# A change to a kernel

A Trainium2 kernel in raw Bass. Each change is traced through the code before it is run; then its result is given, and at the end why.

## The inputs

The reference program's inputs, by name, type and shape:

~~~text
x: float32 [2, 2048, 512]
ctx_1024: float32 [2, 154, 512]
itok_BxS2_4_31999: int32 [2, 154]
ctxb_2048x64: float32 [2, 154, 64]
mask_BxS2_ik0: int32 [2, 154]
L0_xattn_A: float32 [64, 64]
L0_xattn_Bmat: float32 [512, 64]
L0_xattn_Cmat: float32 [64, 512]
L0_xattn_W_in: float32 [512, 512]
L0_xattn_b_in: float32 [512]
L0_xattn_W_qkv: float32 [1536, 512]
L0_xattn_b_qkv: float32 [1536]
L0_xattn_W_o: float32 [512, 512]
L0_xattn_b_o: float32 [512]
L0_xattn_W_prog: float32 [512, 64]
L0_xattn_b_prog: float32 [512]
L0_xattn_g1: float32 [512]
L0_xattn_beta1: float32 [512]
L0_xattn_g2: float32 [512]
L0_xattn_beta2: float32 [512]
L1_xattn_Wq: float32 [512, 1024]
L1_xattn_bq: float32 [1024]
L1_xattn_Wk: float32 [512, 1024]
L1_xattn_bk: float32 [1024]
L1_xattn_Wv: float32 [512, 1024]
L1_xattn_bv: float32 [1024]
L1_xattn_Wo: float32 [1024, 512]
L1_xattn_bo: float32 [512]
L1_xattn_gamma: float32 [512]
L1_xattn_beta: float32 [512]
~~~

## The kernel

This version passes the check below. Parts that the changes do not touch are left out, as marked.

~~~python
from collections import Counter
from contextlib import ExitStack
import concourse.bass as bass
from concourse import mybir
F32 = mybir.dt.float32
F32R = mybir.dt.float32r
I32 = mybir.dt.int32
ALU = mybir.AluOpType
ACT = mybir.ActivationFunctionType
AX_X = mybir.AxisListType.X
P = 128
D = 512
KC = D // P
BATCH, SEQ = 2, 2048
TOKENS = BATCH * SEQ
BLOCK = 512
TILES = BLOCK // P
NBLK = TOKENS // BLOCK
BLK_PER_BATCH = SEQ // BLOCK
SLOTS = 2 * TILES
KEYS = 154
MAIN = P
REM = KEYS - MAIN
GAP = 32
CW = 2 * MAIN + 2 * GAP
HD = 64
PAIRW = 2 * KEYS
SECOND = MAIN + GAP
PW = SECOND + KEYS
STATE = 64
EPS = 1e-5
SCALE = 1.0 / 8.0
MASKED = 3.0e38
NO_KEY = 2.0e38
CHUNK = 16
CHUNKS = SEQ // CHUNK
ROUNDS = 2
SETTLED = 2.0 ** -18
def load_row(row):
    return row.rearrange("(a n) -> a n", a=1).broadcast_to([P, row.shape[0]])
PREV, CUR, NEXT = -1, 0, 1
TURN, AHEAD, VALUES, LOW_X, LOW_CAT, FILL, DRAIN, REFILL, STORE = range(9)
TAIL = (
    dict(ON=(0, DRAIN), OT=(1, REFILL), OL=(2, LOW_CAT), WO=(3, FILL), RD=(4, TURN), RN=(6, DRAIN), ST=(6, STORE),
         YT=(7, REFILL), YL=(8, LOW_CAT), U=(9, FILL)),
    dict(ON=(0, DRAIN), OT=(1, REFILL), OL=(2, LOW_CAT), WO=(3, FILL), RD=(4, LOW_X), RN=(5, DRAIN), ST=(7, STORE)),
)
HEAD = (
    dict(LD=((0, STORE), (0, STORE), (2, STORE), (6, STORE)),
         LN=((0, STORE), (1, STORE), (5, STORE), (8, STORE)),
         BI=((2, STORE), (4, STORE), (7, STORE), (10, STORE)),
         XT=((1, FILL), (3, FILL), (6, FILL), (9, FILL)),
         XL=((2, LOW_X), (4, LOW_X), (8, LOW_X), (10, LOW_X)),
         Q=((10, FILL), (12, FILL), (13, FILL), (16, FILL))),
    dict(LD=((0, STORE), (0, STORE), (0, STORE), (7, STORE)),
         HS=((0, TURN), (1, TURN), (2, TURN), (4, TURN)),
         SS=((4, FILL), (7, FILL), (8, FILL), (10, FILL)),
         XT=((5, FILL), (7, FILL), (8, FILL), (12, FILL)),
         BI=((5, DRAIN), (7, DRAIN), (9, DRAIN), (12, DRAIN)),
         XL=((6, LOW_X), (8, LOW_X), (9, LOW_X), (13, LOW_X)),
         Q=((13, FILL), (17, FILL), (22, FILL), (25, FILL), (29, FILL), (32, FILL), (34, FILL), (36, FILL))),
)
OF_TILE = ("RD", "RN", "ST")
def places(layer):
    pairs = KC if layer == 0 else 2 * KC
    steps = TILES * pairs
    put = [(g - 2, AHEAD, "S", g) for g in range(steps)] + [(g, TURN, "PT", g) for g in range(steps)]
    put += [(g + 1, VALUES, "PV", g) for g in range(steps)]
    for o in range(steps // KC):
        for kind, (step, phase) in TAIL[layer].items():
            if kind not in OF_TILE or layer == 0:
                put.append((KC * (o + 1) + step, phase, kind, o))
            elif o % 2:
                put.append((KC * (o + 1) + step, phase, kind, o // 2))
    for kind, at in HEAD[layer].items():
        put += [(step - steps, phase, kind, j) for j, (step, phase) in enumerate(at)]
    return steps, put
class Plan:
    def __init__(self, steps, put):
        self.steps, self.put = steps, sorted(put, key=lambda x: (x[0], x[1]))
    def start(self):
        early = [(kind, NEXT, idx) for step, _, kind, idx in self.put if step < 0]
        return sorted(early, key=lambda x: ("LD", "HS", "LN").index(x[0]) if x[0] in ("LD", "HS", "LN") else 3)
    def items(self, first=False, last=False):
        at = []
        for rel in (PREV, CUR, NEXT):
            if (rel == PREV and first) or (rel == NEXT and last):
                continue
            for step, phase, kind, idx in self.put:
                here = step + rel * self.steps
                if 0 <= here < self.steps:
                    at.append((here, phase, kind, rel, idx))
        return [(kind, rel, idx) for _, _, kind, rel, idx in sorted(at, key=lambda x: (x[0], x[1]))]
    def end(self):
        return [(kind, CUR, idx) for step, _, kind, idx in self.put if step >= self.steps]
ALSO = {"SS": ("T", "drained"), "XT": ("T",), "OT": ("T",), "YT": ("T",),
        "XL": ("split", "drained"), "OL": ("split", "drained"), "YL": ("split", "drained"),
        "Q": ("G",), "U": ("G", "cat_read"), "WO": ("cat_read",)}
def counted(items, par):
    n = Counter()
    for kind, rel, idx in items:
        n[kind] += 1
        n.update(ALSO.get(kind, ()))
        if kind in ("LD", "ST"):
            n[kind, TILES * ((par + rel) % 2) + idx] += 1
    return n
class Item:
    def __init__(self, kind, blk, par, idx, seen, per=None, trip=0):
        self.kind, self.blk, self.par, self.idx = kind, blk, par, idx
        self.seen, self.per, self.trip = Counter(seen), per or {}, trip
    def done(self, x):
        return self.seen[x] + (self.per[x] * self.trip if self.per.get(x) else 0)
    def side(self, x):
        assert self.per.get(x, 0) % 2 == 0
        return self.seen[x] % 2
    @property
    def batch(self):
        return self.blk // BLK_PER_BATCH
    @property
    def tile(self):
        return self.blk * TILES + self.idx
    @property
    def slot(self):
        return TILES * self.par + self.idx
def walk(eng, plan):
    base = Counter()
    def straight(some, n, par):
        for kind, rel, idx in some:
            yield Item(kind, n + rel, (par + rel) % 2, idx, base)
            base.update(counted([(kind, rel, idx)], par))
    yield from straight(plan.start(), -1, 1)
    yield from straight(plan.items(first=True), 0, 0)
    body = plan.items()
    trips = (NBLK - 2) // 2
    per = counted(body, 1) + counted(body, 0)
    with eng.Fori(0, trips, 1) as i:
        seen = Counter(base)
        for half in range(2):
            n, par = 2 * i + (1 + half), (1 + half) % 2
            for kind, rel, idx in body:
                yield Item(kind, n + rel, (par + rel) % 2, idx, seen, per, i)
                seen.update(counted([(kind, rel, idx)], par))
    for x in per:
        base[x] += per[x] * trips
    yield from straight(plan.items(last=True), NBLK - 1, (NBLK - 1) % 2)
    yield from straight(plan.end(), NBLK - 1, (NBLK - 1) % 2)
def after(eng, sem, value):
    if isinstance(value, int) and value <= 0:
        return
    eng.wait_ge(sem, value)
class Chain:
    def __init__(self, eng, sem):
        self.eng, self.sem, self.n = eng, sem, 0
    def then(self, ins):
        self.n += 1
        ins.then_inc(self.sem, 1)
        self.eng.wait_ge(self.sem, self.n)
def product(nc, out, stationary, moving, start, stop):
    (sh, sl), (mh, ml) = stationary, moving
    nc.tensor.matmul(out, sh, mh, start=start, stop=False)
    nc.tensor.matmul(out, sh, ml, start=False, stop=False)
    return nc.tensor.matmul(out, sl, mh, start=False, stop=stop)
def build(nc, a, y_dram):
    scratch = nc.dram_tensor("x1_dram", (TOKENS, D), F32, kind="Internal").ap()
    with ExitStack() as ctx:
        sb, sem = makers(nc, ctx)
        keep = dict(
            ident=sb("ident", [P, P], F32),
            hu=sb("hu", [P, BATCH, 1 + SEQ], F32),
            aa=sb("aa", [P, STATE], F32),
            cc=sb("cc", [P, D], F32),
            room=sb("room", [P, 3, KC * 2 * D], F32),
            room_in=sem("room_in"),
            bank=[ctx.enter_context(nc.psum_tensor(f"bank{i}", [P, 512], F32)) for i in range(8)],
        )
        with ExitStack() as c0:
            sb0, _ = makers(nc, c0)
            l0 = attention_tensors(sb0, "0", KC)
            l0 |= dict(
                wu=[sb0(f"wu_{x}", [P, KC, P], F32R) for x in ("high", "low")],
                ubias=sb0("ubias", [P, 1], F32),
                mod=sb0("mod", [P, BATCH, D], F32),
            )
            with ExitStack() as cp:
                prepare_layer0(nc, cp, sem, a, keep, l0)
            with ExitStack() as cw:
                run_layer(nc, cw, sem, 0, keep, l0, a["x"], scratch,
                          [a[w].rearrange("(k p) n -> p k n", p=P) for w in ("Wk", "Wv", "Wo")])
        with ExitStack() as c1:
            sb1, _ = makers(nc, c1)
            l1 = attention_tensors(sb1, "1", 2 * KC)
            l1 |= dict(
                mask=sb1("mask", [P, BATCH, 2, KEYS], F32),
                gamma=sb1("gamma", [P, D], F32),
                beta=sb1("beta", [P, D], F32),
            )
            with ExitStack() as cs:
                scan_and_prepare_layer1(nc, cs, sem, a, keep, l1)
            with ExitStack() as cw:
                run_layer(nc, cw, sem, 1, keep, l1, scratch, y_dram)
def makers(nc, ctx):
    sb = lambda name, shape, dt: ctx.enter_context(nc.sbuf_tensor(name, shape, dt))
    sem = lambda name: ctx.enter_context(nc.semaphore(name))
    return sb, sem
def attention_tensors(sb, tag, pairs):
    width = pairs * P
    return dict(
        pairs=pairs,
        wq=[sb(f"wq{tag}_{x}", [P, KC, width], F32R) for x in ("high", "low")],
        wo=[sb(f"wo{tag}_{x}", [P, pairs, D], F32R) for x in ("high", "low")],
        nbq=sb(f"nbq{tag}", [P, pairs], F32),
        kbd=sb(f"kbd{tag}", [P, BATCH, pairs, PAIRW], F32),
        vm=sb(f"vm{tag}", [P, BATCH, width], F32),
        vr=sb(f"vr{tag}", [P, BATCH, pairs, P], F32),
        bo=sb(f"bo{tag}", [P, D], F32),
    )
def evacuate_keys(nc, bank, l, u, bias):
    for e, (main, rem) in enumerate(((0, MAIN), (KEYS + REM, KEYS))):
        rows = slice(HD * e, HD * e + HD)
        nc.scalar.activation(l["kbd"][rows, :, u, main:main + MAIN],
                             bank[rows, 0:2 * MAIN].rearrange("p (b k) -> p b k", b=BATCH),
                             ACT.Identity, bias=bias[rows])
        last = nc.scalar.activation(l["kbd"][rows, :, u, rem:rem + REM],
                                    bank[rows, 2 * MAIN:CW].rearrange("p (b k) -> p b k", b=BATCH)[:, :, 0:REM],
                                    ACT.Identity, bias=bias[rows])
    return last
def evacuate_values(nc, bank, l, group, col):
    if group < BATCH:
        return nc.scalar.activation(l["vm"][:, group, col:col + D], bank[:], ACT.Copy)
    first = col // P
    for b in range(BATCH):
        for e in range(2):
            src = bank[GAP * b:GAP * b + REM, :].rearrange("p (u e d) -> p u e d", e=2, d=HD)[:, :, e, :]
            last = nc.scalar.activation(l["vr"][GAP * e:GAP * e + REM, b, first:first + D // P,
                                                HD * e:HD * e + HD], src, ACT.Copy)
    return last
def context_columns(group):
    return slice(group * MAIN, group * MAIN + (MAIN if group < BATCH else 2 * GAP))
def context_transposes(nc, bank, src, group, ident):
    w = MAIN if group < BATCH else 2 * GAP
    for k in range(KC):
        last = nc.tensor.transpose(bank[:, w * k:w * k + w], src[0:w, group, P * k:P * k + P], ident[0:w, 0:w])
    return last
def split_weight(nc, dve, l_pair, src, done):
    high, low = l_pair
    nc.vector.tensor_copy(high, src).then_inc(done[0], 1)
    done[1] += 1
    dve.wait_ge(done[0], done[1])
    nc.vector.tensor_tensor(low, src, high.bitcast(F32), ALU.subtract).then_inc(done[0], 1)
    done[1] += 1
def prepare_layer0(nc, ctx, sem, a, keep, l0):
    sb, _ = makers(nc, ctx)
    bank, ident = keep["bank"], keep["ident"]
    NQKV = 3 * KC
    nat = keep["room"][:, 0:2, :].rearrange("p a (r n) -> p (a r) n", n=D)
    g1, b1 = sb("g1_row", [P, D], F32), sb("beta1_row", [P, D], F32)
    wt = sb("wt", [P, 4, KC, D], F32)
    product_out = sb("product_out", [P, D], F32)
    vbo = sb("values_bias_through_wo", [P, D], F32)
    wb = sb("wb", [P, NQKV], F32)
    bqkv = sb("bqkv_col", [P, NQKV], F32)
# ... lines 262 to 289 left out
    SMALL = 16 * 14
    block = ctx.enter_context(nc.Block())
    @block.sync
    def _(sp):
        sp.wait_ge(padded, 1)
        for b in range(BATCH):
            sp.dma_start(cx[:, b, :], a["ctx"][b, 0:MAIN, :]).then_inc(ctx_in, 16)
            sp.dma_start(cx[GAP * b:GAP * b + REM, 2, :], a["ctx"][b, MAIN:KEYS, :]).then_inc(ctx_in, 16)
        sp.dma_start(g1[:], load_row(a["g1"])).then_inc(row_in, 16)
        sp.dma_start(b1[:], load_row(a["beta1"])).then_inc(row_in, 16)
        wqkv = a["W_qkv"].rearrange("(m r p) n -> m p r n", p=P, r=KC)
        for m in (1, 2, 0):
            sp.dma_start(nat[:, KC * m:KC * m + KC, :], wqkv[m]).then_inc(w_in[m], 16)
        sp.dma_start(nat[:, NQKV:, :], a["W_o"].rearrange("(r p) n -> p r n", p=P)).then_inc(w_in[3], 16)
# ... lines 304 to 483 left out
def scan_and_prepare_layer1(nc, ctx, sem, a, keep, l1):
    sb, _ = makers(nc, ctx)
    bank, ident, hu, aa = keep["bank"], keep["ident"], keep["hu"], keep["aa"]
    U = l1["pairs"]
    W = U * P
# ... lines 489 to 507 left out
    SMALL = 16 * (4 + 7)
    SCAN_STEPS = ROUNDS * CHUNK
    JOB_BANKS = 5
    FIRST_JOB = 4
    def jobs_after(step):
        if step is None:
            return range((SCAN_STEPS - FIRST_JOB + 1) // 2, len(jobs))
        n, odd = divmod(step - FIRST_JOB, 2)
        return [n] if n >= 0 and not odd and n < len(jobs) else []
    before = hu[:, :, 0:SEQ].rearrange("p b (c s) -> p b c s", s=CHUNK)
# ... lines 518 to 536 left out
    def _(pool):
        nc.gpsimd.memset(cx[0:2 * GAP, 2, :], 0.0).then_inc(padded, 1)
        nc.gpsimd.memset(ones[:], 1.0).then_inc(consts, 1)
        nc.gpsimd.memset(l1["kbd"][:], 0.0).then_inc(zeroed, 1)
        nc.gpsimd.memset(l1["vr"][:], 0.0).then_inc(zeroed, 1)
    @block.tensor
    def _(pe):
        def scan_step(t, s):
            for b in range(BATCH):
                pe.wait_ge(h_ready, BATCH * s + b + 1)
                nc.tensor.matmul(bank[b][0:STATE, 0:CHUNKS], aa[:], before[:, b, :, bass.ds(t, 1)],
                                 start=True, stop=True).then_inc(z_ready, 1)
# ... lines 549 to 590 left out
        def scan_step(t, s):
            for b in range(BATCH):
                act.wait_ge(z_ready, BATCH * s + b + 1)
                nc.scalar.activation(state[0:STATE, b, :, bass.ds(t, 1)], bank[b][0:STATE, 0:CHUNKS].unsqueeze(2),
                                     ACT.Silu).then_inc(h_ready, 1)
# ... lines 596 to 657 left out
def run_layer(nc, ctx, sem, layer, keep, l, src_dram, dst_dram, next_weights=()):
    sb, _ = makers(nc, ctx)
    name = lambda x: f"{x}_l{layer}"
    U = l["pairs"]
# ... lines 662 to 686 left out
    S, PT, O, T, G, W = keep["bank"][0:2], keep["bank"][2], keep["bank"][3], keep["bank"][4:6], keep["bank"][6], keep["bank"][7]
# ... lines 688 to 704 left out
    def _(sp):
        for it in walk(sp, plan):
            if it.kind == "LD":
                if layer == 0:
                    after(sp, s["out_ready"], it.done("RN"))
                else:
                    after(sp, slot_out[it.slot], 16 * it.done(("ST", it.slot)))
                sp.dma_start(ring[:, it.slot, :], src_dram[rows(it), :]).then_inc(slot_in[it.slot], 16)
                if next_weights and isinstance(it.blk, int) and it.blk == 1 and it.idx < 3:
                    sp.dma_start(keep["room"][:, it.idx, :].rearrange("p (k n) -> p k n", n=next_weights[it.idx].shape[2]), next_weights[it.idx]).then_inc(keep["room_in"], 16)
            elif it.kind == "ST":
                sp.wait_ge(s["out_ready"], it.done("ST") + 1)
                if layer == 0:
                    sp.dma_start(dst_dram[rows(it), :], out[:, it.idx % 2, :]).then_inc(slot_out[it.idx % 2], 16)
# ... lines 719 to 723 left out
    def _(pe):
        def transposes(it, chunk):
            after(pe, s["T_drained"], it.done("T") - 1)
            for k in range(KC):
                last = nc.tensor.transpose(T[it.side("T")][:, P * k:P * k + P], chunk(k), ident[:])
            last.then_inc(s[it.kind + "_filled"], 1)
        for it in walk(pe, plan):
            if it.kind == "SS":
                pe.wait_ge(s["hs_ready"], it.done("SS") + 1)
                after(pe, s["T_drained"], it.done("T") - 1)
                nc.tensor.matmul(T[it.side("T")][:], hs[:, it.idx, :], cc[:], start=True, stop=True).then_inc(
                    s["SS_filled"], 1)
            elif it.kind == "XT":
                if layer == 0:
                    pe.wait_ge(s["tile_normed"], it.done("XT") + 1)
                    transposes(it, lambda k: xn[:, it.idx % 2, P * k:P * k + P])
                else:
# ... lines 741 to 765 left out
            elif it.kind == "PV":
# ... lines 767 to 769 left out
                if first:
                    after(pe, s["heads_ready"], it.done("ON"))
                nc.tensor.matmul(O[:, col:col + P], pt[:, side, 2 * P:3 * P],
                                 vr[:, bass.ds(it.batch * (U * P) + u * P, P)], start=first, stop=False)
# ... lines 774 to 777 left out
                last.then_inc(s["pv_done"], 1)
            elif it.kind == "OT":
                pe.wait_ge(s["heads_ready"], it.done("ON"))
                transposes(it, lambda k: heads[:, P * k:P * k + P])
            elif it.kind == "WO":
                part = it.idx % 2 if layer else 0
                pe.wait_ge(s["T_drained"], it.done("drained"))
                if part == 0:
                    tile = it.done("WO") if layer == 0 else it.blk * TILES + it.idx // 2
                    after(pe, s["W_drained"], tile)
                for k in range(KC):
                    last = product(nc, W[:], [x[:, k, :] for x in cat], [w[:, KC * part + k, :] for w in l["wo"]],
                                   start=(k == 0 and part == 0), stop=(k == KC - 1 and (part == 1 or layer == 0)))
                last.then_inc(s["cat_used"], 1)
            elif it.kind == "YT":
                pe.wait_ge(s["out_normed"], it.done("YT") + 1)
                transposes(it, lambda k: yn[:, P * k:P * k + P])
            elif it.kind == "U":
# ... lines 796 to 802 left out
    def _(act):
        bank_T = [t[:].rearrange("p (k c) -> p k c", k=KC) for t in T]
        act.wait_ge(s["pads"], 4)
        for it in walk(act, plan):
            if it.kind in ("XT", "OT", "YT"):
                act.wait_ge(s[it.kind + "_filled"], it.done(it.kind) + 1)
                if it.kind == "XT":
                    after(act, s["G_filled"], it.done("Q"))
                    dst = xt[0][:, :, P * it.idx:P * it.idx + P]
# ... lines 812 to 834 left out
    def _(dve):
        bank_T = [t[:].rearrange("p (k c) -> p k c", k=KC) for t in T]
        def statistics(which, x, step, count, ready):
            nc.vector.bn_stats(stats[:, which, :], x).then_inc(step, 1)
            dve.wait_ge(step, count + 1)
            dve.sem_inc(s["passed_dve"], 1)
            nc.vector.bn_aggr(mv[:, which, :], stats[:, which, :]).then_inc(ready, 1)
        for it in walk(dve, plan):
            if it.kind == "LN":
                dve.wait_ge(slot_in[it.slot], 16 * it.done(("LD", it.slot)))
                after(dve, s["tile_normed"], it.done("LN") - 1)
                statistics(it.idx % 2, ring[:, it.slot, :], s["tile_step"], it.done("LN"), s["tile_stats"])
            elif it.kind == "SS":
                dve.wait_ge(slot_in[it.slot], 16 * it.done(("LD", it.slot)))
                dve.wait_ge(s["SS_filled"], it.done("SS") + 1)
                nc.vector.tensor_tensor(ring[:, it.slot, :], T[it.side("T")][:], ring[:, it.slot, :], ALU.add).then_inc(s["T_drained"], 1)
            elif it.kind in ("XL", "OL", "YL"):
                dve.wait_ge(s["T_high"], it.done("split") + 1)
                high, low = ([x[:, :, P * it.idx:P * it.idx + P] for x in xt] if it.kind == "XL" else [x[:] for x in cat])
                nc.vector.tensor_tensor(low, bank_T[it.side("drained")], high.bitcast(F32), ALU.subtract).then_inc(s["T_drained"], 1)
            elif it.kind == "S":
# ... lines 856 to 873 left out
            elif it.kind == "PT":
                dve.wait_ge(s["pt_filled"], it.done("PT") + 1)
                after(dve, s["pv_done"], it.done("PT") - 1)
                nc.vector.tensor_copy(pt[:, it.idx % 2, :], PT[:, 0:3 * P]).then_inc(s["pt_drained"], 1)
            elif it.kind == "ON":
                dve.wait_ge(s["pv_done"], KC * (it.done("ON") + 1))
                nc.vector.reciprocal(inv[:], sums[:, it.idx % 2, :]).then_inc(s["inverses"], 1)
                dve.wait_ge(s["inverses"], it.done("ON") + 1)
                nc.vector.tensor_tensor(heads[:].rearrange("p (h d) -> p h d", d=HD), O[:].rearrange("p (h d) -> p h d", d=HD),
                                        inv[:].unsqueeze(2).to_broadcast([P, 2 * KC, HD]), ALU.mult).then_inc(s["heads_ready"], 1)
            elif it.kind == "RD":
                tile, x = it.done("RD"), ring[:, it.slot, :]
                dve.wait_ge(s["cat_used"], it.done("cat_read"))
                dve.wait_ge(s["bias_added"], tile + 1)
                nc.vector.tensor_tensor(x, W[:], x, ALU.add).then_inc(s["W_drained"], 1)
            elif it.kind == "RN":
                tile, x = it.done("RN"), ring[:, it.slot, :]
                dve.wait_ge(s["W_drained"], tile + 1)
                after(dve, s["out_normed"], tile)
                statistics(2, x, s["out_step"], tile, s["out_stats"])
    @block.gpsimd
    def _(pool):
# ... lines 896 to 899 left out
        def normalised(which, out, x, step, count, done):
# ... lines 901 to 908 left out
            if layer == 0:
                after(pool, *((s["YT_filled"], it.done("RN")) if which == 2 else (s["XT_filled"], it.done("LN") - 1)))
            pool.sem_inc(s["passed_pool"], 1)
            nc.gpsimd.tensor_scalar(out, x, rstd[:, which, 1:2], rstd[:, which, 0:1], ALU.mult, ALU.add).then_inc(done, 1)
        for it in walk(pool, plan):
# ... lines 914 to 921 left out
            elif it.kind == "HS":
                after(pool, s["SS_filled"], it.done("SS"))
                nc.gpsimd.tensor_copy(hs[:, it.idx, :], hu_flat[:, hu_cols(it)]).then_inc(s["hs_ready"], 1)
            elif it.kind == "RN":
                tile, x = it.done("RN"), ring[:, it.slot, :]
                pool.wait_ge(s["out_stats"], tile + 1)
                normalised(2, yn[:] if layer == 0 else x, x, s["out_rstd"], tile, s["out_normed"])
# ... lines 929 to 938 left out
_INS = {
# ... lines 940 to 947 left out
def kernel(**inputs):
# ... lines 949 to 954 left out
    for short, name in _INS.items():
# ... lines 956 to 959 left out
        args[short] = nc.dram_tensor(f"in_{short}_dram", x.shape, _mybir.dt.from_np(x.dtype), kind="ExternalInput").ap()
    y = nc.dram_tensor("y_dram", (TOKENS, D), _mybir.dt.float32, kind="ExternalOutput").ap()
# ... lines 962 to 965 left out
~~~

## The check

Each version is built for the chip and then run in the instruction-level simulator with its race detector on. The run must end, and the outputs must be finite and agree with the reference within bounds. A version can fail by a data race, a semaphore race, a deadlock, NaN or inf, wrong values, a read of memory that it has not written, or a refusal by the build. The simulator fills memory that was never written with NaN and refuses most reads of bytes that still belong to an earlier tile.

## Change 1, to the kernel above

~~~diff
--- before.py
+++ after.py
@@ -41,9 +41,9 @@
 PREV, CUR, NEXT = -1, 0, 1
 TURN, AHEAD, VALUES, LOW_X, LOW_CAT, FILL, DRAIN, REFILL, STORE = range(9)
 TAIL = (
-    dict(ON=(0, DRAIN), OT=(1, REFILL), OL=(2, LOW_CAT), WO=(3, FILL), RD=(4, TURN), RN=(6, DRAIN), ST=(6, STORE),
-         YT=(7, REFILL), YL=(8, LOW_CAT), U=(9, FILL)),
-    dict(ON=(0, DRAIN), OT=(1, REFILL), OL=(2, LOW_CAT), WO=(3, FILL), RD=(4, LOW_X), RN=(5, DRAIN), ST=(7, STORE)),
+    dict(ON=(0, DRAIN), OT=(2, REFILL), OL=(3, LOW_CAT), WO=(4, FILL), RD=(5, LOW_X), RN=(6, DRAIN), ST=(6, STORE),
+         YT=(8, REFILL), YL=(9, LOW_CAT), U=(10, FILL)),
+    dict(ON=(0, DRAIN), OT=(2, REFILL), OL=(3, LOW_CAT), WO=(4, FILL), RD=(5, LOW_X), RN=(6, DRAIN), ST=(8, STORE)),
 )
 HEAD = (
     dict(LD=((0, STORE), (0, STORE), (2, STORE), (6, STORE)),
@@ -51,14 +51,14 @@
          BI=((2, STORE), (4, STORE), (7, STORE), (10, STORE)),
          XT=((1, FILL), (3, FILL), (6, FILL), (9, FILL)),
          XL=((2, LOW_X), (4, LOW_X), (8, LOW_X), (10, LOW_X)),
-         Q=((10, FILL), (12, FILL), (13, FILL), (16, FILL))),
-    dict(LD=((0, STORE), (0, STORE), (0, STORE), (7, STORE)),
+         Q=((11, FILL), (13, FILL), (14, FILL), (15, FILL))),
+    dict(LD=((0, STORE), (0, STORE), (0, STORE), (8, STORE)),
          HS=((0, TURN), (1, TURN), (2, TURN), (4, TURN)),
-         SS=((4, FILL), (7, FILL), (8, FILL), (10, FILL)),
-         XT=((5, FILL), (7, FILL), (8, FILL), (12, FILL)),
+         SS=((4, FILL), (6, FILL), (8, FILL), (11, FILL)),
+         XT=((5, FILL), (7, FILL), (9, FILL), (12, FILL)),
          BI=((5, DRAIN), (7, DRAIN), (9, DRAIN), (12, DRAIN)),
-         XL=((6, LOW_X), (8, LOW_X), (9, LOW_X), (13, LOW_X)),
-         Q=((13, FILL), (17, FILL), (22, FILL), (25, FILL), (29, FILL), (32, FILL), (34, FILL), (36, FILL))),
+         XL=((6, LOW_X), (8, LOW_X), (10, LOW_X), (13, LOW_X)),
+         Q=((14, FILL), (18, FILL), (22, FILL), (26, FILL), (30, FILL), (31, FILL), (34, FILL), (35, FILL))),
 )
 OF_TILE = ("RD", "RN", "ST")
 def places(layer):
~~~

### Trace

1. The hunks, in order.
 - TAIL layer 0: OT 1→2, OL 2→3, WO 3→4, RD (4, TURN)→(5, LOW_X), YT 7→8, YL 8→9, U 9→10; ON, RN and ST stay. This touches the T banks, `cat`, W, G, the ring and `out`.
 - TAIL layer 1: OT, OL and WO go one step later, RN 5→6, ST 7→8; RD stays. Same buffers without U and without `out`.
 - HEAD layer 0: only Q moves, to 11, 13, 14, 15 (G, the query tensor, `xt`). XT and XL are context lines: XT 1, 3, 6, 9 and XL 2, 4, 8, 10.
 - HEAD layer 1: the last LD 7→8, SS to 4, 6, 8, 11, XT to 5, 7, 9, 12, XL to 6, 8, 10, 13, Q retimed. This touches the ring slots, T, `xt` and G.
 No shape, allocation or semaphore name changes.

2. Are any items lost by a later step? `items` handles PREV, CUR and NEXT, so a step must stay below 2·steps. Layer 0: U of o=3 is at 16+10=26, below 32. Layer 1: ST of o=7 is at 32+8=40, below 64. Counts per block are unchanged, so `assert self.per.get(x, 0) % 2 == 0` sees the same totals.

3. Query timing, layer 0. S of g is at g-2, so the first reads of pairs 0..3 are at steps -2, -1, 0, 1 (AHEAD). The new Q items fall at -5, -3, -2, -1. The last reads by the preceding block, taking g = 4·tile + pair, are at 10, 11, 12, 13, and the new Q steps 11, 13, 14, 15 follow each. XL3 is at 10 LOW_X, before Q0 at 11. The next XT0 at step 1 has all four Q items before it, and `after(act, s["G_filled"], it.done("Q"))` covers `xt` reuse. The query buffer's own waits are left out; the order of places gives no objection.

4. G in layer 0. U falls at 14, 2, 6, 10 (mod 16), Q at 11, 13, 14, 15. At step 14 FILL, U (CUR) sorts before Q (NEXT) on every engine, since all engines walk one list. The old table had a tie at 13 resolved the same way.

5. Residual path, layer 0, o=0. WO is at 8 FILL, RD at 9 LOW_X, the next WO at 12 FILL. WO waits `after(pe, s["W_drained"], tile)`, and the previous RD precedes it in the list. RN at 10 DRAIN follows RD at 9, and ST at 10 STORE waits `out_ready`. YT at 12 REFILL waits `out_normed`, produced from the RN at 10. YL is at 13 and U at 14. The next OL, which rewrites `cat`, is at 11 against WO at 8 and at 15 against U at 14. No cycle appears in these.

6. The T banks need more care. A fill takes `T[it.side("T")]`, where the side is the parity of all earlier T fills. An XL, OL or YL drain takes `bank_T[it.side("drained")]`, the parity of all earlier drains. Nothing ties an XL to its XT or an OL to its OT except equal position in the two sequences. The wait `dve.wait_ge(s["T_high"], it.done("split") + 1)` also counts positions only. Question: do both sequences still agree in kind?
 Layer 0 before the change, around step 6: fills OT0 at 5 REFILL, XT2 at 6 FILL, YT at 7 REFILL; drains OL0 at 6 LOW_CAT, XL2 at 8 LOW_X, YL at 8 LOW_CAT. They agree.

7. Layer 0 after the change, steady state. Fills: YT 0R, XT0 1F, OT 2R, XT1 3F, YT 4R, XT2 6F, OT0 6R, YT 8R, XT3 9F, OT1 10R, YT 12R, OT2 14R. Drains: YL 1, XL0 2, OL 3, XL1 4, YL 5, OL0 at 7 LOW_CAT, XL2 at 8 LOW_X, YL 9, XL3 10, OL1 11, YL 13, OL2 15.
 The fills go XT2 then OT0, and the drains go OL0 then XL2. This pair is swapped.

8. Does it already occur in the first block? With `first=True` the PREV items vanish. Fills are then XT0, XT1, XT2, OT0 at 1F, 3F, 6F, 6R, and drains XL0, XL1, OL0, XL2. `start` has only added HEAD's matched XT/XL pairs and early S items; those give 4 fills and 4 drains. So XT2 is fill index 6, side 0, OT0 is index 7, side 1, while OL0 is drain index 6, side 0, and XL2 is drain index 7, side 1.

9. What OL0 does: it waits for `T_high` ≥ 7. The printed XT/OT/YT branch of ACT follows the same list, so its seventh high copy is XT2's, and OT0's is the eighth. OL0 then executes `tensor_tensor(low, bank_T[0], high.bitcast(F32), ALU.subtract)` with `high` = `cat` high. The bank holds transposed XT2 data, and the `cat` high written by ACT's OT0 copy is not covered by the value waited for.

10. Could another wait order OL0 after ACT's OT0 copy? Earlier on DVE are PT 7 and S 9 of step 7. `dve.wait_ge(s["pt_filled"], ...)` shows PE reached PT 7, past OT0's transposes, but PT 7 needs only the exponentials of g=7, placed at step 5, before ACT's OT0 at 6 REFILL. S 9 on DVE needs PE's scores for g=9; with two S banks those need g=7 released. ACT's work for g=9 comes after OT0 in ACT's list, but DVE's S branch is left out, and whether it waits for that work cannot be read. No printed line makes DVE wait for ACT's OT0 copy. The `cat` high write and read are thus unordered, a first-use read included, since `cat` high has no earlier printed writer.

11. Does PE stall on this? OT0 (index 7) waits `T_drained` ≥ 6, met by XL1's drain. The following fill, index 8, waits ≥ 7, met by OL0. Counts still advance, so there is no deadlock. If the hidden S branch did close step 10, OL0 would still write transposed x minus `cat` high as a low part, and XL2 transposed heads minus `xt` high: finite and far from a rounding residue, corrupting the projections.

12. Layer 1, steady. Fills: OT 2R, SS0 4F, XT0 5F, SS1 6F, OT0 6R, XT1 7F, SS2 8F, XT2 9F, OT1 10R, SS3 11F, XT3 12F. Drains: OL 3, SS0 4F, XL0 6 LOW_X, SS1 6F, OL0 7 LOW_CAT, XL1 8 LOW_X, SS2 8F, XL2 10, OL1 11 LOW_CAT, SS3 11F, XL3 13. They match kind for kind.

13. Layer 1 remainder: for o odd, RD is at +5 LOW_X after WO at +4 FILL, RN at +6, ST at +8. The first RD is at 13, and the next part-0 WO at 16 FILL waits on `W_drained`. The last LD at step 8 waits `slot_out` for its own slot. Nothing fails here.

14. Weighing. The swap of OL0 and XL2 in layer 0 is certain in every block followed by another. Its first effect is DVE reading `cat` high on a `T_high` count that XT2 met, while ACT's OT0 write is unordered: a data race. Wrong values lie behind it if an unprinted wait happens to order the two. The forecast is a race report in layer 0's first block.

Verdict before the run: it fails with a data race (chance of passing: 3 in 100).

### Result

The version failed with a data race.

~~~text
RaceCondition: Single-core race (core 0)
READ(catT_high_l0) without proper synchronization with prior op WRITE(catT_high_l0) which is Activation instruction #94, but this READ is only synchronized with Activation instructions through #93.
Prior Instruction I-2866 : ACT Activation wait:S[OT_filled_l0]>=1 out=[dt.float32r@catT_high_l0_set:[[512, 128], [1, 512]]] in=[dt.float32@bank5_set:[[512, 128], [1, 512]], 0, 1, 0] func=ActivationFunctionType.Copy  update:S[T_high_l0]++1
Current Instruction I-3633 : DVE TensorTensor wait:S[T_high_l0]>=7 out=[dt.float32r@catT_low_l0_set:[[512, 128], [1, 512]]] in=[dt.float32@bank4_set:[[512, 128], [1, 512]], dt.float32@catT_high_l0_set:[[512, 128], [1, 512]]] op=AluOpType.subtract  update:S[T_drained_l0]++1
~~~

## Trying a fix

Steps 7 to 9 found this: I-3633 is OL0, waiting `T_high_l0` >= 7 and reading bank4, XT2's; I-2866 is OT0's copy, Activation #94, from bank5. XL2 must precede OL0: step 7 LOW_X does that and keeps the new OT steps.

~~~diff
--- before.py
+++ after.py
@@ -51,5 +51,5 @@
          BI=((2, STORE), (4, STORE), (7, STORE), (10, STORE)),
          XT=((1, FILL), (3, FILL), (6, FILL), (9, FILL)),
-         XL=((2, LOW_X), (4, LOW_X), (8, LOW_X), (10, LOW_X)),
+         XL=((2, LOW_X), (4, LOW_X), (7, LOW_X), (10, LOW_X)),
          Q=((11, FILL), (13, FILL), (14, FILL), (15, FILL))),
     dict(LD=((0, STORE), (0, STORE), (0, STORE), (8, STORE)),
~~~

At step 7 LOW_X sorts before LOW_CAT, so the layer 0 drains become XL1, YL, XL2, OL0, YL, XL3, the same order as the fills, in the first block too. XL2 still follows XT2 at 6 FILL, and OT0 needs only drains that precede it. No count or space changes. Layer 1 already agrees kind for kind. The remaining risk is a left-out wait tied to the moved Q or U items. Chance of passing: 88 in 100.

The patched version passed the check.

The run confirms that the patched version passes (not run on a chip). The patch cures the fault: fills and drains pair again, and all of change 1 stays. "XL2 must precede OL0" holds only while XT2 is filled before OT0; XT2 at 7 FILL would restore the pairing too, untested. XL2 gives up one step of distance from XT2. The "remaining risk" named in left-out waits did not show.

## Why change 1 failed

In layer 0 a T drain is tied to its fill only by position: `bank_T[it.side("drained")]` takes the parity of earlier drains, and the `T_high` wait counts high copies of any kind. That rule comes from the code. Before change 1, OT0 at 5 and OL0 at 6 both preceded XT2 and XL2.

A chip would be harmed (not run): whatever the timing, both low parts come from the wrong bank.

The trace in hindsight. Steps 7 to 9 decided it. The result settles step 10's doubt about the left-out DVE S branch: no wait there orders OL0 behind OT0's copy.

Two claims are false. Step 1 says of TAIL layer 1 that "RD stays", but the diff moves it from (4, LOW_X) to (5, LOW_X). Step 13 uses the right value, +5, so nothing rests on the slip. Step 8 says that `start` has only added XT/XL pairs and early S items, but it also adds HEAD's LD, LN, BI and Q items; none of these is counted in `T` or `drained`, so the indices of step 8 stand. Step 3 rested on left-out lines for the query waits; its recount of the places is right, and the patched version, which keeps the new Q steps, passed. Step 14's "certain in every block followed by another" also holds, since XT2 and XL2 are NEXT items.

To carry over. When a schedule table moves fills or drains that share alternating banks and a common counter, list both sequences in sorted order, phases included, and check that they agree kind for kind.
